# A change to a kernel

A Trainium2 kernel in raw Bass. Each change is traced through the code before it is run; then its result is given, and at the end why.

## The inputs

From the reference program:

~~~python
kernel_name = 'mk_xattn_ffn_d2_seqx_r8_13cc3f'
~~~

The reference program's inputs, by name, type and shape:

~~~text
x: float32 [16, 128, 256]
ctx_512: float32 [16, 128, 64]
L0_xattn_Wq: float32 [2048, 256]
L0_xattn_w_kc_q: float32 [16, 128, 192]
L0_xattn_w_kc_kv: float32 [16, 128, 64]
L0_xattn_W_qr: float32 [16, 192, 64]
L0_xattn_W_kr: float32 [16, 64, 64]
L0_xattn_Wo: float32 [256, 2048]
L0_ffn_gate_w: float32 [256, 8]
L0_ffn_fc1_w: float32 [8, 256, 256]
L0_ffn_fc1_b: float32 [8, 256]
L0_ffn_fc2_w: float32 [8, 256, 256]
L0_ffn_fc2_b: float32 [8, 256]
L0_ffn_alpha: float32 [8]
L1_xattn_Wq: float32 [256, 256]
L1_xattn_Wkv_expand: float32 [512, 64]
L1_xattn_Wout: float32 [256, 256]
L1_ffn_w_gate: float32 [704, 256]
L1_ffn_w_up: float32 [704, 256]
L1_ffn_w_down: float32 [256, 704]
L1_ffn_up_reorder_index: int32 [256]
L1_ffn_down_reorder_index: int32 [704]
~~~

## The kernel

This version passes the check below. Parts that the changes do not touch are left out, as marked.

~~~python
from contextlib import ExitStack
import numpy as np
import concourse.bass as bass
from concourse import mybir
ALU = mybir.AluOpType
ACT = mybir.ActivationFunctionType
AX = mybir.AxisListType
F32 = mybir.dt.float32
BF16 = mybir.dt.bfloat16
U32 = mybir.dt.uint32
F32R = mybir.dt.float32r
P = 128
NB = 16
D = 256
DC = D // P
DCTX = 64
H0, K0, DQ0, R0 = 16, 128, 192, 64
HALF = DQ0 // 2
NPAIR = H0 // 2
NE, TOPK = 8, 2
INTER = 256
IC = INTER // P
H1, HD1 = 16, 16
V1 = HD1 + 1
FF = 704
# ... lines 26 to 29 left out
GB = 2
GT = GB * P
NG = NB // GB
GB2 = 4
T2 = GB2 * P
NG2 = NB // GB2
SIGN_EXP = 0x7F800000
ROUND_FP8 = 1.5 * 2.0 ** 20
def build(nc, a, out):
    with ExitStack() as ctx:
        def sb(name, shape, dt=F32):
            return ctx.enter_context(nc.sbuf_tensor(name, shape, dt))
# ... lines 42 to 55 stand in the diff
        mv = sb("mv", [P, NB, 2])
        st6 = sb("st6", [P, NB, 6])
        rstd = sb("rstd", [P, NB])
        unread = sb("unread", [P, 1])
# ... lines 60 to 63 left out
        gatew = sb("gatew", [P, DC, NE])
        ropek_c = sb("ropek_c", [P, DCTX])
        ropek_s = sb("ropek_s", [P, DCTX])
# ... lines 67 to 85 stand in the diff
                v = region[0:parts, at:at + (n + 1) // 2].bitcast(BF16)
                v = v[:, 0:n]
            else:
                v = region[0:parts, at:at + n]
            names = "abcd"[:len(shape)]
            if len(shape) > 1:
# ... lines 92 to 106 stand in the diff
        qT = carve(raw, 12288, P, [2, GT])
        kvTg = carve(raw, 12800, P, [GT])
        prob = carve(raw, 13056, P, [2, 4, P])
        probT = carve(raw, 14080, P, [2, 4, P])
# ... lines 111 to 135 stand in the diff
        wout1 = carve(raw, 2048, P, [DC, D])
        vaug = carve(raw, 2560, P, [NB, H1, V1])
# ... lines 138 to 141 left out
        ctx3 = carve(raw, 13056, P, [D])
# ... lines 143 to 161 stand in the diff
        tm = carve(raw, 2816, P, [FF])
        qt = carve(raw, 3520, P, [2, FF], BF16)
        sxg = carve(raw, 4224, P, [4])
        st = carve(raw, 4228, P, [4, 2])
        ps = ctx.enter_context(nc.psum_tensor("ps", [P, 8, 512], F32))
        def bank(i):
            return ps[:, i, :]
        def bank16(i):
            return ps[:, i, :].bitcast(BF16)
        ld_x, ld_w, ld_c, ld_f = sem("ld_x"), sem("ld_w"), sem("ld_c"), sem("ld_f")
        ld_f1 = sem("ld_f1")
# ... lines 173 to 177 left out
        ln_stats, ln_rstd = sem("ln_stats"), sem("ln_rstd")
# ... lines 179 to 185 stand in the diff
        s_mm, s_max, s_exp = sem("s_mm"), sem("s_max"), sem("s_exp")
# ... lines 187 to 190 left out
        l_stats, l_rstd, l_xn, l_mm, l_out = (sem("l_stats"), sem("l_rstd"), sem("l_xn"), sem("l_mm"),
                                              sem("l_out"))
        g_mm, g_out = sem("g_mm"), sem("g_out")
        ld_2, ld_3, ld_i, ld_g = sem("ld_2"), sem("ld_3"), sem("ld_i"), sem("ld_g")
        ld_d = sem("ld_d")
        gate_exp, gate_max, comb_ready = sem("gate_exp"), sem("gate_max"), sem("comb_ready")
        h_mm, h_out, f_mm, f_acc, f_cp = sem("h_mm"), sem("h_out"), sem("f_mm"), sem("f_acc"), sem("f_cp")
        n_a, n_stats, n_eps, n_rstd, n_xn, n_mm, n_out = (sem("n_a"), sem("n_stats"), sem("n_eps"), sem("n_rstd"),
                                                          sem("n_xn"), sem("n_mm"), sem("n_out"))
        w3_ready, v3_mm, v3_out = sem("w3_ready"), sem("v3_mm"), sem("v3_out")
# ... lines 201 to 220 left out
        def wait(eng, s, v):
            if isinstance(v, int) and v <= 0:
                return
            eng.wait_ge(s, v)
# ... lines 225 to 237 left out
        def stage(g, i, lag, steps, groups=NG):
            if isinstance(g, int):
                f = g * steps + i - lag
                if f < 0 or f >= groups * steps:
                    return None
                return f // steps, f % steps
            back = -((i - lag) // steps)
            return g - back, (i - lag) % steps
        def pipeline(eng, groups, steps, body):
            for i in range(steps):
                body(0, i)
            with eng.Fori(1, groups) as g:
                for i in range(steps):
                    body(g, i)
            for i in range(steps):
                body(groups, i)
        B_LAG, S_LAG, T_LAG, O_LAG, U_LAG = 1, 2, 3, 4, 5
        Y_AT, L_AT, G_AT = 5, 6, 7
        STEPS2, BIAS_AT, LN_AT = NE + 2, NE, NE + 1
        STEPS3, NG3 = 16, 4
        S3, T3, O3, U3, Y3 = 4, 6, 8, 9, 10
        W_TURNS = 2 * DC * 2 + NF // 2
# ... lines 260 to 279 stand in the diff
            sp.dma_start(fc1, a["L0_ffn_fc1_w"]).then_inc(ld_f1, 16)
            sp.dma_start(fc2, a["L0_ffn_fc2_w"]).then_inc(ld_f1, 16)
            barrier(sp, 2)
            sp.dma_start(wd_n, a["L1_ffn_w_down"]).then_inc(ld_d, 16)
            for name, dst in (("before", before), ("L0_ffn_alpha", alpha), ("L0_ffn_fc1_b", fc1b),
# ... lines 285 to 291 stand in the diff
                sp.wait_ge(x5_done, (g + 1) * STEPS4)
# ... lines 293 to 315 stand in the diff
                at, n = (0, 512) if part == 0 else (512, FF - 512)
                cols = slice(j * FF + at, j * FF + at + n)
# ... lines 318 to 324 left out
        last_turn = (wd_hi[0:LAST_ROWS, NF - 1], wd_lo[0:LAST_ROWS, NF - 1], bank(7)[0:LAST_ROWS, D:2 * D])
# ... lines 326 to 366 stand in the diff
                    return
                grp, p = s
                f = NPAIR * grp + p
                wait(pe, q_scaled, 2 * f + h - 1)
# ... lines 371 to 379 stand in the diff
                if s is None:
# ... lines 381 to 391 left out
            def scores(g, i):
# ... lines 393 to 397 left out
                pe.wait_ge(b_out, f + 1)
# ... lines 399 to 406 stand in the diff
                last.then_inc(s_mm, 1)
# ... lines 408 to 449 left out
            def close_group(g, i):
# ... lines 451 to 471 left out
                if i == G_AT:
                    pe.wait_ge(l_out, grp + 1)
# ... lines 474 to 479 left out
            def body(g, i):
# ... lines 481 to 486 left out
                transpose_c(g, i)
# ... lines 488 to 502 stand in the diff
                        last = nc.tensor.transpose(bank(0)[0:NE, b * P:(b + 1) * P], combg[:, b, :], ident[:])
# ... lines 504 to 511 stand in the diff
                if s is None or s[1] > BIAS_AT:
# ... lines 513 to 519 stand in the diff
                    if e == BIAS_AT:
# ... lines 521 to 528 stand in the diff
                if s is None or i != LN_AT:
                    return
# ... lines 531 to 537 stand in the diff
                    for b in range(GB2):
                        last = nc.tensor.transpose(bank(2 + c)[:, b * P:(b + 1) * P],
                                                   xn4[:, b, c * P:(c + 1) * P], ident[:])
                last.then_inc(n_mm, 1)
            def body2(g, i):
                up(g, i)
                next_x(g, i)
# ... lines 545 to 558 stand in the diff
                if s is None or i % 8 > 2:
                    return
                grp, u = s[0], i % 8
                half = 2 * grp + i // 8
                wait(pe, pj_out, 3 * half + u)
                tok = bass.ds(half * GT, GT)
                for ct in range(DC):
                    o = bank(6)[:, ct * GT:(ct + 1) * GT]
                    if u == 2:
# ... lines 568 to 574 stand in the diff
                if s is None:
                    return
                grp, k = s
                f, half, b, w = STEPS3 * grp + k, 2 * grp + k // 8, k // 4 % 2, k % 4
                if k % 8 == 0:
                    pe.wait_ge(pj_out, 3 * half + 3)
# ... lines 581 to 721 left out
            pipeline(pe, NG4, STEPS4, body4)
        @block.scalar
# ... lines 724 to 735 stand in the diff
                if s is None:
# ... lines 737 to 746 left out
            def probs_out(g, i):
# ... lines 748 to 754 left out
                copy(probT[:, p % 2].rearrange("p k t -> p (k t)"), bank(TB)).then_inc(t_out, 1)
            def ctx_out(g, i):
# ... lines 757 to 764 left out
                copy(ctxhT[:, p, :], bank(MB)[:, 0:GT]).then_inc(u_out, 1)
            def close_group(g, i):
# ... lines 767 to 769 left out
                grp = s[0]
# ... lines 771 to 778 stand in the diff
                         bank(MB)[:, 0:GB * NE].rearrange("p (b e) -> p b e", b=GB)).then_inc(g_out, 1)
            def q_out(g, i):
# ... lines 781 to 787 left out
                copy(qT[:, p % 2, :], bank(BB)[:, 0:GT]).then_inc(b_out, 1)
            def group_kv(g, i):
# ... lines 790 to 794 left out
                copy(kvTg, kvT[:, bass.ds(grp * GT, GT)]).then_inc(kv_copied, 1)
            def body(g, i):
# ... lines 797 to 800 left out
                ctx_out(g, i)
# ... lines 802 to 807 stand in the diff
            def gelu(g, i):
                s = stage(g, i, 0, STEPS2, NG2)
# ... lines 810 to 814 left out
                if e == BIAS_AT:
                    wait(act, f_mm, n - NE)
                    copy(combT, bank(0)[0:NE, :]).then_inc(h_out, 1)
# ... lines 818 to 826 stand in the diff
                    return
# ... lines 828 to 841 stand in the diff
                    last = copy(vaug[:, 2 * n + b, :, 0:HD1],
                                bank(n % 8)[:, b * D:(b + 1) * D].rearrange("p (h d) -> p h d", h=H1))
                last.then_inc(v3_out, 1)
            def project(g, i):
# ... lines 846 to 849 left out
                half = 2 * grp + i // 8
                act.wait_ge(pj_mm, 3 * half + u + 1)
                wait(act, s3_mm, 8 * (half - 1))
                dst = k3[:, i // 8] if u == 2 else q3[:, i // 8, u]
                copy(dst.rearrange("p c t -> p (c t)"), bank(6)).then_inc(pj_out, 1)
# ... lines 855 to 920 left out
            def t_turned(g, i):
# ... lines 922 to 929 left out
                copy(qtT[0:LAST_ROWS, NF - 1, :],
                     bank16(5)[0:LAST_ROWS, (NF - 1) * P:NF * P]).then_inc(t5_out, 1)
# ... lines 932 to 938 left out
        def _(dve):
            V = nc.vector
            def step(ins):
                then_next(dve, ins, dve_step, "dve")
# ... lines 943 to 948 stand in the diff
            step(V.memset(veps[:], 0.0))
            for b in range(NB):
# ... lines 951 to 977 stand in the diff
# ... lines 978 to 986 left out
                V.tensor_tensor(t2[:, h, :], q, rs, ALU.mult).then_inc(q_scaled, 1)
# ... lines 988 to 998 left out
            def normalise(g, i):
# ... lines 1000 to 1007 left out
                V.reciprocal(rsum[:, p % 2, :], o[:, :, DCTX]).then_inc(norm_r, 1)
# ... lines 1009 to 1075 left out
            def accumulate(g, i):
# ... lines 1077 to 1081 left out
                dve.wait_ge(f_mm, n + 1)
# ... lines 1083 to 1093 left out
            def layernorm2(g, i):
# ... lines 1095 to 1098 left out
                wait_apart(dve, f_acc, (NE + 1) * (grp + 1))
# ... lines 1100 to 1107 left out
                for b in range(GB2):
                    last = V.tensor_scalar(xn4[:, b, :], x[:, bass.ds(grp * GB2 + b, 1), :]
# ... lines 1110 to 1115 stand in the diff
            def quantise_weights(q, part):
                k, w = (slice(3 * q, 3 * q + 3), wgu_n[:, 3 * q:3 * q + 3, :]) if q < 4 else \
# ... lines 1118 to 1134 left out
            def weights(g, i):
                if not isinstance(g, int) or g > 0 or i == 0:
                    return
                if i == 1:
                    dve.wait_ge(ld_g, 16 * 2 * NF)
# ... lines 1140 to 1143 left out
            def body2(g, i):
# ... lines 1145 to 1163 stand in the diff
                    return
# ... lines 1165 to 1179 left out
            def normalise3(g, i):
# ... lines 1181 to 1189 left out
                V.tensor_tensor(ctx3.rearrange("p (h d) -> p h d", h=H1), o[:, :, 0:HD1],
                                rsum3.unsqueeze(2).to_broadcast([P, H1, HD1]), ALU.mult).then_inc(o3_out, 1)
# ... lines 1192 to 1318 left out
        def _(pool):
            G = nc.gpsimd
            pool.wait_ge(ln_stats, 1)
            G.tensor_tensor(rstd[:], veps[:], mhalf[:], ALU.pow).then_inc(ln_rstd, 1)
            barrier(pool, 1)
            def add_rope(g, i, h):
# ... lines 1325 to 1331 left out
                for half in range(2):
                    lo, other = half * GT, (1 - half) * GT
# ... lines 1334 to 1336 left out
            def rsqrt_var(g, i):
# ... lines 1338 to 1341 left out
                wait(pool, l_stats, grp + 1)
# ... lines 1343 to 1352 stand in the diff
                s = stage(g, 0, 1, STEPS2, NG2)
                if s is None or i != 1:
                    return
                grp = s[0]
                wait(pool, n_stats, grp + 1)
                G.tensor_tensor(veps[:, 0:GB2], mv[:, 0:GB2, 1], epst[:, 0:GB2], ALU.add).then_inc(n_eps, 1)
                pool.wait_ge(n_eps, grp + 1)
                G.tensor_tensor(rstd[:, 0:GB2], veps[:, 0:GB2], mhalf[:, 0:GB2], ALU.pow).then_inc(n_rstd, 1)
            pool.wait_ge(ld_i, 32)
            for j, name in enumerate(("L1_ffn_w_gate", "L1_ffn_w_up")):
                for k, (at, n) in enumerate(FCH):
                    ix = idx_a[:, k:k + 1] if k < NF - 1 else idx_b[:]
                    if k == NF - 1:
                        pool.wait_ge(pad_set, 1)
# ... lines 1367 to 1373 stand in the diff
                if s is None or s[1] % 4 != 3:
# ... lines 1375 to 1377 left out
                G.tensor_tensor(ve5[:, 0:1], mv5[:, 1:2], epst[:, 0:1], ALU.add).then_inc(x5_eps, 1)
                pool.wait_ge(x5_eps, b + 1)
                G.tensor_tensor(ve5[:, 1:2], ve5[:, 0:1], mhalf[:, 0:1], ALU.pow).then_inc(x5_rstd, 1)
# ... lines 1381 to 1387 left out
def kernel(**inputs):
# ... lines 1389 to 1395 left out
    arr = {"x": c(w["x"].transpose(1, 0, 2)), "ctx": c(w["ctx_512"].transpose(1, 0, 2)),
           "ctxT": c(w["ctx_512"].reshape(NB * P, DCTX).T)}
# ... lines 1398 to 1405 stand in the diff
    arr["L0_ffn_fc2_w"] = c(w["L0_ffn_fc2_w"].reshape(NE, IC, P, D).transpose(2, 0, 1, 3))
# ... lines 1407 to 1421 left out
    two = (HALF, 2, GB, P)
# ... lines 1423 to 1438 left out
~~~

## The check

Each version is built for the chip and then run in the instruction-level simulator with its race detector on. The run must end, and the outputs must be finite and agree with the reference within bounds. A version can fail by a data race, a semaphore race, a deadlock, NaN or inf, wrong values, a read of memory that it has not written, or a refusal by the build. The simulator fills memory that was never written with NaN and refuses most reads of bytes that still belong to an earlier tile. The race detector takes semaphore waits and drains, with what follows from them, as order. Queue order serves between TensorE's matmuls and transposes, except in the row-tile case below; on another engine it does not order a compute instruction's write after an earlier compute instruction's read, whatever the distance. It also counts as data races, when nothing orders them, two engines on one PSUM bank and 32-partition quadrant, reads included; two matmuls from different row tiles of one tiling mode into one bank and quadrant; and two Pool instructions in which different Q7 cores both read or both write the same 16 partitions, the cores being counted from each operand's start partition. A wait on an engine's compute instruction covers its earlier compute instructions. Most reads of SBUF or PSUM bytes last written under another tensor's name are refused, padding included.

## Change 1, to the kernel above

~~~diff
--- before.py
+++ after.py
@@ -42,14 +42,8 @@
         def sem(name):
             return ctx.enter_context(nc.semaphore(name))
         x = sb("x", [P, NB, D])
-        xnT = sb("xnT", [P, 2, DC, NB * P])
-        raw = sb("raw", [P, 16384])
-        wc = sb("wc", [P, DC, H0, DQ0])
-        wc_flat = wc[:].rearrange("p c h q -> p (c h q)")
-        kvaug = sb("kvaug", [P, NB, DCTX + 1])
-        ctxT = sb("ctxT", [DCTX, NB * P])
-        rope_c = sb("rope_c", [HALF, 2, GB, P])
-        rope_s = sb("rope_s", [HALF, 2, GB, P])
+        xn_hi = sb("xn_hi", [P, DC, NB * P], F32R)
+        xn_lo = sb("xn_lo", [P, DC, NB * P], F32R)
         ident = sb("ident", [P, P])
         identb = sb("identb", [P, P], BF16)
         mask = sb("mask", [P, 4, P], BF16)
@@ -67,19 +61,34 @@
         NF = len(FCH)
         idx_a = sb("idx_a", [P, NF - 1], mybir.dt.int32)
         idx_b = sb("idx_b", [FCH[-1][1], 1], mybir.dt.int32)
-        with ExitStack() as early:
-            def sb_early(name, shape):
-                return early.enter_context(nc.sbuf_tensor(name, shape, F32))
-            wqk = sb_early("wqk", [HALF, H0, 2, R0])
-            wvo = sb_early("wvo", [P, NPAIR, D])
-            kvT = sb_early("kvT", [P, NB * P])
-            work = sb_early("work", [P, 7168])
+        arena = sb("arena", [P, 18976])
+        with ExitStack() as first:
+            def sb1(name, shape, dt=F32):
+                return first.enter_context(nc.sbuf_tensor(name, shape, dt))
+            wc_hi = sb1("wc_hi", [P, DC, H0, DQ0], F32R)
+            wc_lo = sb1("wc_lo", [P, DC, H0, DQ0], F32R)
+            wqk = sb1("wqk", [HALF, H0, 2, R0])
+            wvo = sb1("wvo", [P, NPAIR, D])
+            kvT = sb1("kvT", [P, NB * P])
+            kvaug = sb1("kvaug", [P, NB, DCTX + 1])
+            rope_c = sb1("rope_c", [HALF, 2, GB, P])
+            rope_s = sb1("rope_s", [HALF, 2, GB, P])
+        with ExitStack() as second:
+            def sb2(name, shape):
+                return second.enter_context(nc.sbuf_tensor(name, shape, F32R))
+            fc1_hi, fc1_lo = sb2("fc1_hi", [P, NE, DC, INTER]), sb2("fc1_lo", [P, NE, DC, INTER])
+            fc2_hi, fc2_lo = sb2("fc2_hi", [P, NE, IC, D]), sb2("fc2_lo", [P, NE, IC, D])
+            hT_hi, hT_lo = sb2("hT_hi", [P, 2, IC, T2]), sb2("hT_lo", [P, 2, IC, T2])
         wgu_hi = sb("wgu_hi", [P, DC, 2 * FF], F32R)
         wgu_lo = sb("wgu_lo", [P, DC, 2 * FF], F32R)
         wd_hi = sb("wd_hi", [P, NF, D], F32R)
         wd_lo = sb("wd_lo", [P, NF, D], F32R)
+        wqm_hi = sb("wqm_hi", [P, DC, DC, 2, P], F32R)
+        wqm_lo = sb("wqm_lo", [P, DC, DC, 2, P], F32R)
         qxT = sb("qxT", [P, 2, DC, P], F32R)
         qtT = sb("qtT", [P, NF, P], F32R)
+        ctxT = sb("ctxT", [DCTX, NB * P])
+        late = sb("late", [P, 2600])
         def carve(region, at, parts, shape, dt=F32):
             n = int(np.prod(shape))
             if dt == BF16:
@@ -92,15 +101,15 @@
                 v = v.rearrange(f"p ({' '.join(names)}) -> p {' '.join(names)}",
                                 **{k: s for k, s in zip(names[1:], shape[1:])})
             return v
+        raw = arena
         r_wq = carve(raw, 0, P, [H0, D])
         r_wkcq = carve(raw, 4096, P, [H0, DQ0])
-        r_wqrT = carve(raw, 7168, R0, [H0, DQ0])
-        r_wkrT = carve(raw, 10240, R0, [H0, DCTX])
-        r_wkckv = carve(raw, 11264, P, [H0, DCTX])
-        r_woT = carve(raw, 12288, P, [H0, D])
-        xn_all = carve(work, 0, P, [NB, D])
-        ctx_n = carve(work, 4096, P, [NB, DCTX])
-        kvd = carve(work, 5120, P, [NB, 2, DCTX])
+        r_wqrT = carve(raw, 7168, P, [NPAIR, DQ0])
+        r_wkrT = carve(raw, 8704, P, [NPAIR, DCTX])
+        r_wkckv = carve(raw, 9216, P, [H0, DCTX])
+        r_woT = carve(raw, 10240, P, [H0, D])
+        xn_all = carve(raw, 14336, P, [NB // 2, D])
+        kvd = carve(raw, 16384, P, [NB, 2, DCTX])
         t1 = carve(raw, 8192, HALF, [2, 512])
         t2 = carve(raw, 9216, HALF, [2, 512])
         roped = carve(raw, 10240, HALF, [2, 2, 512])
@@ -111,25 +120,25 @@
         ctxh = carve(raw, 15104, P, [2, GB, P])
         nmax = carve(raw, 15616, P, [2, 4])
         rsum = carve(raw, 15624, P, [2, 4])
-        xn2 = carve(work, 0, P, [GB, D])
-        ctxhT = carve(work, 512, P, [NPAIR, GT])
-        xgT = carve(work, 2560, P, [DC, GT])
+        xn2 = carve(raw, 15632, P, [GB, D])
+        ctxhT = carve(raw, 16144, P, [NPAIR, GT])
+        xgT = carve(raw, 18192, P, [DC, GT])
         fc1 = carve(raw, 0, P, [NE, DC, INTER])
         fc2 = carve(raw, 4096, P, [NE, IC, D])
-        hT = carve(raw, 8192, P, [2, IC, T2])
-        xn4 = carve(raw, 10240, P, [GB2, D])
-        combT = carve(raw, 11264, NE, [T2])
-        combg = carve(raw, 11776, P, [GB2, NE])
-        expl = carve(work, 0, P, [NB, NE])
-        above = carve(work, 128, P, [NB, NE, NE])
-        tied = carve(work, 1152, P, [NB, NE, NE])
-        rank = carve(work, 2176, P, [NB, NE])
-        lmax = carve(work, 2304, P, [NB])
-        comb = carve(work, 2432, P, [NB, NE])
-        before = carve(work, 2560, P, [NE, NE])
-        alpha = carve(work, 2624, P, [NE])
-        fc1b = carve(work, 2632, P, [NE, IC])
-        fc2b = carve(work, 2656, NE, [D])
+        hT = carve(raw, 8192, P, [IC, T2])
+        xn4 = carve(raw, 9216, P, [GB2, D])
+        combT = carve(raw, 10240, NE, [T2])
+        combg = carve(raw, 10752, P, [GB2, NE])
+        expl = carve(raw, 10784, P, [NB, NE])
+        above = carve(raw, 10912, P, [NB, NE, NE])
+        tied = carve(raw, 11936, P, [NB, NE, NE])
+        rank = carve(raw, 12960, P, [NB, NE])
+        lmax = carve(raw, 13088, P, [NB])
+        comb = carve(raw, 13104, P, [NB, NE])
+        before = carve(raw, 13232, P, [NE, NE])
+        alpha = carve(raw, 13296, P, [NE])
+        fc1b = carve(raw, 13304, P, [NE, IC])
+        fc2b = carve(raw, 13320, NE, [D])
         wq1 = carve(raw, 0, P, [DC, D])
         wqm = carve(raw, 512, P, [DC, DC, 2, P])
         wkv1 = carve(raw, 1536, DCTX, [2 * D])
@@ -143,19 +152,19 @@
         ctx3T = carve(raw, 13312, P, [DC, P])
         nmax3 = carve(raw, 13568, P, [4, 4])
         rsum3 = carve(raw, 13584, P, [H1])
-        qx_all = carve(raw, 13604, P, [NB, D], BF16)
-        xn5 = carve(raw, 15652, P, [D])
-        m5 = carve(raw, 15908, P, [D])
-        sx_all = carve(raw, 16164, P, [NB])
-        st5 = carve(raw, 16180, P, [6])
-        mv5 = carve(raw, 16186, P, [2])
-        ve5 = carve(raw, 16188, P, [2])
-        s5 = carve(raw, 16190, P, [2])
-        wgu_n = carve(wc_flat, 0, P, [2 * NF, D])
-        wd_n = carve(wc_flat, 3072, P, [DC, FF])
-        wm = carve(wc_flat, 4480, P, [3 * D])
-        ws = carve(wc_flat, 5248, P, [2 * NF + DC])
-        wr = carve(wc_flat, 5264, P, [2 * NF + DC])
+        qx_all = carve(late, 0, P, [NB, D], BF16)
+        xn5 = carve(late, 2048, P, [D])
+        m5 = carve(late, 2304, P, [D])
+        sx_all = carve(late, 2560, P, [NB])
+        st5 = carve(late, 2576, P, [6])
+        mv5 = carve(late, 2582, P, [2])
+        ve5 = carve(late, 2584, P, [2])
+        s5 = carve(late, 2586, P, [2])
+        wgu_n = carve(raw, 13700, P, [2 * NF, D])
+        wd_n = carve(raw, 16772, P, [DC, FF])
+        wm = carve(raw, 18180, P, [3 * D])
+        ws = carve(raw, 18948, P, [2 * NF + DC])
+        wr = carve(raw, 18962, P, [2 * NF + DC])
         tsl = carve(raw, 0, P, [FF])
         tt = carve(raw, 704, P, [FF])
         tv = carve(raw, 1408, P, [2, FF])
@@ -179,7 +188,11 @@
         kv_ready = sem("kv_ready")
         xn_ready = sem("xn_ready")
         norm_r, ln_a = sem("norm_r"), sem("ln_a")
-        prep_mm, prep_act, prep_dve = sem("prep_mm"), sem("prep_act"), sem("prep_dve")
+        prep_mm, prep_hi, prep_lo, prep_whole = sem("prep_mm"), sem("prep_hi"), sem("prep_lo"), sem("prep_whole")
+        ld_ctx, ld_w2, l_lo = sem("ld_ctx"), sem("ld_w2"), sem("l_lo")
+        h_hi = sem("h_hi")
+        fc_hi, fc_lo, h_lo, n_hi, wqm_set, wqm_split = (sem("fc_hi"), sem("fc_lo"), sem("h_lo"), sem("n_hi"),
+                                                        sem("wqm_set"), sem("wqm_split"))
         q_mm, q_scaled, q_roped = sem("q_mm"), sem("q_scaled"), sem("q_roped")
         b_mm, b_out = sem("b_mm"), sem("b_out")
         kv_copied = sem("kv_copied")
@@ -260,20 +273,17 @@
         STEPS4, NG4 = 4, 4
         GU4, Q4, Y4 = 1, 2, 3
         QB, BB, SB, TB, OB, MB = (0, 1), 2, 3, 5, 6, 7
-        CONSTS = [("ctx", ctx_n), ("ctxT", ctxT[:]), ("ropek_c", ropek_c[:]), ("ropek_s", ropek_s[:]),
-                  ("ident", ident[:]), ("rope_c", rope_c[:]), ("rope_s", rope_s[:]),
-                  ("L0_ffn_gate_w", gatew[:]), ("identb", identb[:]), ("mask", mask[:])]
-        N_CONST = len(CONSTS)
+        FIRST = [("ctx", kvaug[:, :, 0:DCTX]), ("ropek_c", ropek_c[:]), ("ropek_s", ropek_s[:]), ("ident", ident[:])]
+        WEIGHTS2 = [("L0_xattn_W_qr", r_wqrT), ("L0_xattn_W_kr", r_wkrT), ("L0_xattn_w_kc_kv", r_wkckv),
+                    ("L0_xattn_Wo", r_woT)]
+        CONSTS = [("rope_c", rope_c[:]), ("rope_s", rope_s[:]), ("L0_ffn_gate_w", gatew[:]),
+                  ("identb", identb[:]), ("mask", mask[:])]
         block = ctx.enter_context(nc.Block())
         @block.sync
         def _(sp):
             sp.dma_start(x[:], a["x"]).then_inc(ld_x, 16)
             sp.dma_start(r_wq, a["L0_xattn_Wq"]).then_inc(ld_w, 16)
             sp.dma_start(r_wkcq, a["L0_xattn_w_kc_q"]).then_inc(ld_w, 16)
-            sp.dma_start(r_wqrT, a["L0_xattn_W_qr"]).then_inc(ld_w, 16)
-            sp.dma_start(r_wkrT, a["L0_xattn_W_kr"]).then_inc(ld_w, 16)
-            sp.dma_start(r_wkckv, a["L0_xattn_w_kc_kv"]).then_inc(ld_w, 16)
-            sp.dma_start(r_woT, a["L0_xattn_Wo"]).then_inc(ld_w, 16)
             sp.dma_start(idx_a[:], a["idx_a"]).then_inc(ld_i, 16)
             sp.dma_start(idx_b[:], a["idx_b"]).then_inc(ld_i, 16)
             barrier(sp, 1)
@@ -285,7 +295,7 @@
                               ("L0_ffn_fc2_b", fc2b)):
                 sp.dma_start(dst, a[name]).then_inc(ld_2, 16)
             barrier(sp, 3)
-            for name, dst in (("L1_xattn_Wq", wq1), ("L1_xattn_Wkv", wkv1), ("L1_xattn_Wout", wout1)):
+            for name, dst in (("L1_xattn_Wq", wq1), ("L1_xattn_Wkv", wkv1), ("L1_xattn_Wout", wout1), ("ctxT", ctxT[:])):
                 sp.dma_start(dst, a[name]).then_inc(ld_3, 16)
             barrier(sp, 4)
             with sp.Fori(0, NG4) as g:
@@ -293,23 +303,26 @@
                 sp.dma_start(out[:, bass.ds(g * STEPS4, STEPS4), :],
                              x[:, bass.ds(g * STEPS4, STEPS4), :]).then_inc(stored, 16)
             sp.wait_ge(stored, 16 * NG4)
-        PREP_WC, PREP_QK, PREP_VO, PREP_KV, PREP_LN = H0, H0 // 4, NPAIR // 2, NB // 4, NB // 2
-        PREP = PREP_WC + PREP_QK + PREP_VO + PREP_KV + PREP_LN
+        PREP = ([("x", g) for g in range(NB // 4)] + [("wc", h) for h in range(H0)]
+                + [("x", g) for g in range(NB // 4, NB // 2)] + [("qk", n) for n in range(H0 // 4)]
+                + [("vo", n) for n in range(NPAIR // 2)] + [("kv", n) for n in range(NB // 4)])
+        def is_split(n):
+            return PREP[n][0] in ("x", "wc")
+        def uses(n, split):
+            return sum(is_split(m) == split for m in range(n + 1))
         def prep_out(n):
             b = bank(n % 8)
-            if n < PREP_WC:
-                return b[:, 0:DC * DQ0].rearrange("p (c q) -> p c q", c=DC), wc[:, :, n, :]
-            n -= PREP_WC
-            if n < PREP_QK:
-                return (b[0:HALF, :].rearrange("p (h a d) -> p h a d", h=4, a=2), wqk[:, 4 * n:4 * n + 4])
-            n -= PREP_QK
-            if n < PREP_VO:
-                return b.rearrange("p (h o) -> p h o", h=2), wvo[:, 2 * n:2 * n + 2, :]
-            n -= PREP_VO
-            if n < PREP_KV:
-                return b, kvT[:, 512 * n:512 * n + 512]
-            n -= PREP_KV
-            return (b.rearrange("p (c t) -> p c t", c=DC), xnT[:, 1, :, GT * n:GT * n + GT])
+            kind, m = PREP[n]
+            if kind == "wc":
+                return (b[:, 0:DC * DQ0].rearrange("p (c q) -> p c q", c=DC), wc_hi[:, :, m, :], wc_lo[:, :, m, :])
+            if kind == "x":
+                t = slice(GT * m, GT * m + GT)
+                return b.rearrange("p (c t) -> p c t", c=DC), xn_hi[:, :, t], xn_lo[:, :, t]
+            if kind == "qk":
+                return b[0:HALF, :].rearrange("p (h a d) -> p h a d", h=4, a=2), wqk[:, 4 * m:4 * m + 4], None
+            if kind == "vo":
+                return b.rearrange("p (h o) -> p h o", h=2), wvo[:, 2 * m:2 * m + 2, :], None
+            return b, kvT[:, 512 * m:512 * m + 512], None
         def turned(u):
             if u < 4 * DC:
                 j, hc, part = u // 4, u // 2 % DC, u % 2
@@ -326,41 +339,48 @@
         @block.tensor
         def _(pe):
             mm = nc.tensor.matmul
-            pe.wait_ge(ld_c, 16 * N_CONST)
-            pe.wait_ge(ld_w, 16 * 6)
-            for n in range(PREP):
+            def mm3(o, w_hi, w_lo, m_hi, m_lo, start, stop):
+                mm(o, w_hi, m_lo, start=start, stop=False)
+                mm(o, w_lo, m_hi, start=False, stop=False)
+                return mm(o, w_hi, m_hi, start=False, stop=stop)
+            pe.wait_ge(ld_ctx, 16 * len(FIRST))
+            for n, (kind, m) in enumerate(PREP):
                 if n >= 8:
-                    pe.wait_ge(prep_dve if n % 2 else prep_act, (n - 8) // 2 + 1)
-                to, _ = prep_out(n)
-                if n < PREP_WC:
-                    for c in range(DC):
-                        last = mm(to[:, c, :], r_wq[:, n, c * P:(c + 1) * P], r_wkcq[:, n, :])
-                elif n < PREP_WC + PREP_QK:
-                    for k in range(4):
-                        h = 4 * (n - PREP_WC) + k
-                        for half in range(2):
-                            last = mm(to[:, k, half, :], r_wqrT[:, h, half * HALF:(half + 1) * HALF],
-                                      r_wkrT[:, h, :])
-                elif n < PREP_WC + PREP_QK + PREP_VO:
-                    for k in range(2):
-                        for odd in range(2):
-                            h = 4 * (n - PREP_WC - PREP_QK) + 2 * k + odd
-                            last = mm(to[64 * odd:64 * odd + 64, k, :], r_wkckv[:, h, :], r_woT[:, h, :])
-                elif n < PREP - PREP_LN:
-                    for k in range(4):
-                        b = 4 * (n - PREP_WC - PREP_QK - PREP_VO) + k
-                        pe.wait_ge(kv_ready, 2)
-                        last = nc.tensor.transpose(to[:, k * P:(k + 1) * P],
-                                                   kvd[:, b].rearrange("p a d -> p (a d)"), ident[:])
-                else:
-                    g = n - (PREP - PREP_LN)
-                    pe.wait_ge(xn_ready, GB * (g + 1))
+                    split = is_split(n - 8)
+                    pe.wait_ge(prep_lo if split else prep_whole, uses(n - 8, split))
+                to = prep_out(n)[0]
+                if kind == "x":
+                    pe.wait_ge(xn_ready, GB * (m + 1))
                     for k in range(GB):
                         for c in range(DC):
                             last = nc.tensor.transpose(to[:, c, k * P:(k + 1) * P],
-                                                       xn_all[:, GB * g + k, c * P:(c + 1) * P], ident[:])
+                                                       xn_all[:, (GB * m + k) % (NB // 2), c * P:(c + 1) * P],
+                                                       ident[:])
+                elif kind == "wc":
+                    pe.wait_ge(ld_w, 32)
+                    for c in range(DC):
+                        last = mm(to[:, c, :], r_wq[:, m, c * P:(c + 1) * P], r_wkcq[:, m, :])
+                elif kind == "qk":
+                    pe.wait_ge(ld_w2, 16 * len(WEIGHTS2))
+                    for k in range(4):
+                        h = 4 * m + k
+                        r = slice(64 * (h % 2), 64 * (h % 2) + 64)
+                        for half in range(2):
+                            last = mm(to[:, k, half, :], r_wqrT[r, h // 2, half * HALF:(half + 1) * HALF],
+                                      r_wkrT[r, h // 2, :])
+                elif kind == "vo":
+                    for k in range(2):
+                        for odd in range(2):
+                            h = 4 * m + 2 * k + odd
+                            last = mm(to[64 * odd:64 * odd + 64, k, :], r_wkckv[:, h, :], r_woT[:, h, :])
+                else:
+                    pe.wait_ge(kv_ready, 2)
+                    for k in range(4):
+                        last = nc.tensor.transpose(to[:, k * P:(k + 1) * P],
+                                                   kvd[:, 4 * m + k].rearrange("p a d -> p (a d)"), ident[:])
                 last.then_inc(prep_mm, 1)
             barrier(pe, 1)
+            pe.wait_ge(ld_c, 16 * len(CONSTS))
             def query(g, i, h):
                 s = stage(g, i, 0, NPAIR)
                 if s is None:
@@ -371,9 +391,10 @@
                 o = bank(QB[h])[0:HALF, :]
                 for half in range(2):
                     for c in range(DC):
-                        last = mm(o[:, half * GT:(half + 1) * GT],
-                                  wc[:, c, 2 * p + h, half * HALF:(half + 1) * HALF],
-                                  xnT[:, 1, c, bass.ds(grp * GT, GT)], start=(c == 0), stop=(c == DC - 1))
+                        w = (c, 2 * p + h, slice(half * HALF, (half + 1) * HALF))
+                        tok = bass.ds(grp * GT, GT)
+                        last = mm3(o[:, half * GT:(half + 1) * GT], wc_hi[:, *w], wc_lo[:, *w],
+                                   xn_hi[:, c, tok], xn_lo[:, c, tok], c == 0, c == DC - 1)
                 last.then_inc(q_mm, 1)
             def to_rank(g, i):
                 s = stage(g, i, B_LAG, NPAIR)
@@ -399,8 +420,8 @@
                 if p == 0:
                     pe.wait_ge(kv_copied, grp + 1)
                 wait(pe, s_exp, f)
-                for h in range(2):
-                    for b in range(GB):
+                for b in range(GB):
+                    for h in range(2):
                         last = mm(bank(SB + h)[:, b * P:(b + 1) * P],
                                   qT[64 * h:64 * h + 64, p % 2, b * P:(b + 1) * P],
                                   kvTg[64 * h:64 * h + 64, b * P:(b + 1) * P])
@@ -488,15 +509,20 @@
                 to_rank(g, i)
             pipeline(pe, NG, NPAIR, body)
             barrier(pe, 2)
-            pe.wait_ge(ld_f1, 32)
             pe.wait_ge(ld_2, 64)
             def up(g, i):
                 s = stage(g, i, 0, STEPS2, NG2)
                 if s is None or i > BIAS_AT:
                     return
                 grp, e = s
-                n = (NE + 1) * grp + e
-                wait(pe, h_out, n if e < 2 else n - 1)
+                if e == 0:
+                    wait(pe, h_out, grp)
+                elif e == 1:
+                    wait(pe, n_out, grp)
+                else:
+                    pe.wait_ge(h_hi, IC * (NE * grp + e - 1))
+                if isinstance(g, int) and e < NE:
+                    pe.wait_ge(fc_lo, e + 1)
                 if e == BIAS_AT:
                     pe.wait_ge(f_cp, grp + 1)
                     for b in range(GB2):
@@ -504,8 +530,9 @@
                 else:
                     for m in range(IC):
                         for c in range(DC):
-                            last = mm(bank(2 * (e % 2) + m), fc1[:, e, c, m * P:(m + 1) * P],
-                                      xnT[:, 0, c, bass.ds(grp * T2, T2)], start=(c == 0), stop=(c == DC - 1))
+                            w, tok = (e, c, slice(m * P, (m + 1) * P)), bass.ds(grp * T2, T2)
+                            last = mm3(bank(2 * (e % 2) + m), fc1_hi[:, *w], fc1_lo[:, *w],
+                                       xn_hi[:, c, tok], xn_lo[:, c, tok], c == 0, c == DC - 1)
                 last.then_inc(h_mm, 1)
             def down(g, i):
                 s = stage(g, i, 1, STEPS2, NG2)
@@ -513,7 +540,10 @@
                     return
                 grp, e = s
                 n = (NE + 1) * grp + e
-                pe.wait_ge(h_out, n + 1)
+                if e == BIAS_AT:
+                    pe.wait_ge(h_out, grp + 1)
+                else:
+                    pe.wait_ge(h_lo, IC * (NE * grp + e + 1))
                 wait(pe, f_acc, n - (0 if e == 0 else 1))
                 for b in range(GB2):
                     o = bank(4 + 2 * (e % 2) + b // 2)[:, (b % 2) * D:(b % 2 + 1) * D]
@@ -521,8 +551,9 @@
                         last = mm(o, combT[:, b * P:(b + 1) * P], fc2b)
                     else:
                         for m in range(IC):
-                            last = mm(o, hT[:, e % 2, m, b * P:(b + 1) * P], fc2[:, e, m, :],
-                                      start=(m == 0), stop=(m == IC - 1))
+                            h = (e % 2, m, slice(b * P, (b + 1) * P))
+                            last = mm3(o, hT_hi[:, *h], hT_lo[:, *h], fc2_hi[:, e, m, :], fc2_lo[:, e, m, :],
+                                       m == 0, m == IC - 1)
                 last.then_inc(f_mm, 1)
             def next_x(g, i):
                 s = stage(g, 0, 1, STEPS2, NG2)
@@ -531,7 +562,7 @@
                 grp = s[0]
                 pe.wait_ge(n_xn, grp + 1)
                 if not isinstance(g, int) or g < NG2:
-                    pe.wait_ge(h_out, (NE + 1) * (grp + 1) + NE)
+                    pe.wait_ge(h_hi, IC * NE * (grp + 2))
                 else:
                     pe.wait_ge(n_out, grp)
                 for c in range(DC):
@@ -545,14 +576,14 @@
                 down(g, i)
             pipeline(pe, NG2, STEPS2, body2)
             barrier(pe, 3)
-            pe.wait_ge(ld_3, 48)
+            pe.wait_ge(ld_3, 64)
             for n in range(NB // 2):
                 wait(pe, v3_out, n - 7)
                 for b in range(2):
                     last = mm(bank(n % 8)[:, b * D:(b + 1) * D], ctxT[:, (2 * n + b) * P:(2 * n + b + 1) * P],
                               wkv1[:, D:2 * D])
                 last.then_inc(v3_mm, 1)
-            pe.wait_ge(w3_ready, 1)
+            pe.wait_ge(wqm_split, 2)
             pe.wait_ge(v3_out, NB // 2)
             def project(g, i):
                 s = stage(g, i, 0, STEPS3, NG3)
@@ -568,7 +599,8 @@
                         last = mm(o, wkv1[:, ct * P:(ct + 1) * P], ctxT[:, tok])
                     else:
                         for c in range(DC):
-                            last = mm(o, wqm[:, c, ct, u, :], xnT[:, 1, c, tok], start=(c == 0), stop=(c == DC - 1))
+                            last = mm3(o, wqm_hi[:, c, ct, u, :], wqm_lo[:, c, ct, u, :],
+                                       xn_hi[:, c, tok], xn_lo[:, c, tok], c == 0, c == DC - 1)
                 last.then_inc(pj_mm, 1)
             def scores3(g, i):
                 s = stage(g, i, S3, STEPS3, NG3)
@@ -724,12 +756,16 @@
         def _(act):
             def copy(o, i):
                 return nc.scalar.activation(o, i, ACT.Copy)
+            for name, dst in FIRST:
+                act.dma_start(dst, a[name]).then_inc(ld_ctx, 16)
+            for name, dst in WEIGHTS2:
+                act.dma_start(dst, a[name]).then_inc(ld_w2, 16)
             for name, dst in CONSTS:
                 act.dma_start(dst, a[name]).then_inc(ld_c, 16)
-            for n in range(0, PREP, 2):
+            for n in range(len(PREP)):
                 act.wait_ge(prep_mm, n + 1)
-                src, dst = prep_out(n)
-                copy(dst, src).then_inc(prep_act, 1)
+                src, dst, _ = prep_out(n)
+                copy(dst, src).then_inc(prep_hi if is_split(n) else prep_whole, 1)
             barrier(act, 1)
             def exps(g, i):
                 s = stage(g, i, S_LAG, NPAIR)
@@ -771,8 +807,9 @@
                 if i == L_AT:
                     act.wait_ge(l_mm, grp + 1)
                     src = bank(MB).rearrange("p (c t) -> p c t", c=DC)
+                    wait(act, l_lo, grp)
                     copy(xgT[:, :, :], src)
-                    copy(xnT[:, 0, :, bass.ds(grp * GT, GT)], src).then_inc(l_out, 1)
+                    copy(xn_hi[:, :, bass.ds(grp * GT, GT)], src).then_inc(l_out, 1)
                 if i == G_AT:
                     act.wait_ge(g_mm, grp + 1)
                     copy(logits[:, bass.ds(grp * GB, GB), :],
@@ -802,6 +839,12 @@
                 q_out(g, i)
             pipeline(act, NG, NPAIR, body)
             barrier(act, 2)
+            def split_expert(e):
+                if e < NE:
+                    copy(fc1_hi[:, e], fc1[:, e])
+                    copy(fc2_hi[:, e], fc2[:, e]).then_inc(fc_hi, 1)
+            act.wait_ge(ld_f1, 32)
+            split_expert(0)
             act.wait_ge(gate_max, 1)
             nc.scalar.activation(expl, expl, ACT.Exp).then_inc(gate_exp, 1)
             act.wait_ge(ld_2, 64)
@@ -818,9 +861,12 @@
                     return
                 wait(act, f_mm, n - 1 if e >= 2 else n - 2)
                 for m in range(IC):
-                    last = nc.scalar.activation(hT[:, e % 2, m, :], bank(2 * (e % 2) + m), ACT.Gelu,
-                                                bias=fc1b[:, e, m:m + 1])
-                last.then_inc(h_out, 1)
+                    wait(act, h_lo, IC * (NE * grp + e - 1) + m + 1)
+                    nc.scalar.activation(hT[:, m, :], bank(2 * (e % 2) + m), ACT.Gelu, bias=fc1b[:, e, m:m + 1])
+                    nc.scalar.activation(hT_hi[:, e % 2, m, :], bank(2 * (e % 2) + m), ACT.Gelu,
+                                                bias=fc1b[:, e, m:m + 1]).then_inc(h_hi, 1)
+                if isinstance(g, int):
+                    split_expert(e + 1)
             def next_x(g, i):
                 s = stage(g, 0, 1, STEPS2, NG2)
                 if s is None or i != LN_AT:
@@ -828,14 +874,16 @@
                 grp = s[0]
                 act.wait_ge(n_mm, grp + 1)
                 for c in range(DC):
-                    last = copy(xnT[:, 1, c, bass.ds(grp * T2, T2)], bank(2 + c))
-                last.then_inc(n_out, 1)
+                    last = copy(xn_hi[:, c, bass.ds(grp * T2, T2)], bank(2 + c))
+                last.then_inc(n_hi, 1)
             def body2(g, i):
                 gelu(g, i)
                 next_x(g, i)
             pipeline(act, NG2, STEPS2, body2)
             barrier(act, 3)
             act.wait_ge(w3_ready, 1)
+            act.wait_ge(wqm_set, 1)
+            copy(wqm_hi[:], wqm).then_inc(wqm_split, 1)
             for n in range(NB // 2):
                 act.wait_ge(v3_mm, n + 1)
                 for b in range(2):
@@ -943,6 +991,17 @@
             V.memset(mhalf[:], -0.5)
             V.memset(epst[:], LN_EPS)
             V.memset(kvaug[:, :, DCTX:DCTX + 1], 1.0)
+            dve.wait_ge(ld_ctx, 16 * len(FIRST))
+            hc = DCTX // 2
+            kv, tmp = kvaug[:, :, 0:DCTX], kvd[:, :, 1, :]
+            V.tensor_tensor(tmp[:, :, 0:hc], kv[:, :, hc:DCTX],
+                            ropek_s[:, 0:hc].unsqueeze(1).to_broadcast([P, NB, hc]), ALU.mult)
+            step(V.tensor_tensor(tmp[:, :, hc:DCTX], kv[:, :, 0:hc],
+                                 ropek_s[:, hc:DCTX].unsqueeze(1).to_broadcast([P, NB, hc]), ALU.mult))
+            step(V.tensor_tensor(kv, kv, ropek_c[:].unsqueeze(1).to_broadcast([P, NB, DCTX]), ALU.mult))
+            step(V.tensor_tensor(kv, kv, tmp, ALU.add))
+            V.tensor_copy(kvd[:, :, 0, :], kv).then_inc(kv_ready, 1)
+            V.tensor_copy(kvd[:, :, 1, :], kv).then_inc(kv_ready, 1)
             dve.wait_ge(ld_x, 16)
             for b in range(NB):
                 V.bn_stats(st6[:, b, :], x[:, b, :])
@@ -951,27 +1010,21 @@
                 last = V.bn_aggr(mv[:, b, :], st6[:, b, :])
             step(last)
             V.tensor_scalar(veps[:], mv[:, :, 1], LN_EPS, None, ALU.add).then_inc(ln_stats, 1)
-            dve.wait_ge(ld_c, 16 * N_CONST)
-            hc = DCTX // 2
-            cb = ropek_c[:].unsqueeze(1).to_broadcast([P, NB, DCTX])
-            tmp = kvd[:, :, 1, :]
-            V.tensor_tensor(kvaug[:, :, 0:DCTX], ctx_n, cb, ALU.mult)
-            V.tensor_tensor(tmp[:, :, 0:hc], ctx_n[:, :, hc:DCTX],
-                            ropek_s[:, 0:hc].unsqueeze(1).to_broadcast([P, NB, hc]), ALU.mult)
-            step(V.tensor_tensor(tmp[:, :, hc:DCTX], ctx_n[:, :, 0:hc],
-                                 ropek_s[:, hc:DCTX].unsqueeze(1).to_broadcast([P, NB, hc]), ALU.mult))
-            step(V.tensor_tensor(kvaug[:, :, 0:DCTX], kvaug[:, :, 0:DCTX], tmp, ALU.add))
-            V.tensor_copy(kvd[:, :, 0, :], kvaug[:, :, 0:DCTX]).then_inc(kv_ready, 1)
-            V.tensor_copy(kvd[:, :, 1, :], kvaug[:, :, 0:DCTX]).then_inc(kv_ready, 1)
             dve.wait_ge(ln_rstd, 1)
-            for b in range(NB):
-                V.tensor_scalar(xn_all[:, b, :], x[:, b, :], mv[:, b, 0:1], rstd[:, b:b + 1],
-                                ALU.subtract, ALU.mult).then_inc(xn_ready, 1)
-            for n in range(1, PREP, 2):
-                dve.wait_ge(prep_mm, n + 1)
-                src, dst = prep_out(n)
-                V.tensor_copy(dst, src).then_inc(prep_dve, 1)
+            def normalise_half(first):
+                for b in range(first, first + NB // 2):
+                    V.tensor_scalar(xn_all[:, b % (NB // 2), :], x[:, b, :], mv[:, b, 0:1], rstd[:, b:b + 1],
+                                    ALU.subtract, ALU.mult).then_inc(xn_ready, 1)
+            normalise_half(0)
+            dve.wait_ge(prep_mm, NB // 4)
+            normalise_half(NB // 2)
+            for n in range(len(PREP)):
+                if is_split(n):
+                    dve.wait_ge(prep_hi, uses(n, True))
+                    src, hi, lo = prep_out(n)
+                    V.tensor_tensor(lo, src, hi.bitcast(F32), ALU.subtract).then_inc(prep_lo, 1)
             barrier(dve, 1)
+            dve.wait_ge(ld_c, 16 * len(CONSTS))
             rc = rope_c[:].rearrange("p a b t -> p (a b t)")
             rs = rope_s[:].rearrange("p a b t -> p (a b t)")
             def rope(g, i, h):
@@ -1110,6 +1163,15 @@
                                            .rearrange("p a d -> p (a d)"), mv[:, b, 0:1], rstd[:, b:b + 1],
                                            ALU.subtract, ALU.mult)
                 last.then_inc(n_xn, 1)
+            def next_x_lo(g, i):
+                s = stage(g, 0, 1, STEPS2, NG2)
+                if s is None or i != LN_AT:
+                    return
+                tok = bass.ds(s[0] * T2, T2)
+                dve.wait_ge(n_hi, s[0] + 1)
+                for c in range(DC):
+                    last = V.tensor_tensor(xn_lo[:, c, tok], bank(2 + c), xn_hi[:, c, tok].bitcast(F32), ALU.subtract)
+                last.then_inc(n_out, 1)
             for j in range(2):
                 last = V.memset(wgu_n[LAST_ROWS:P, NF * j + NF - 1, :], 1.0)
             last.then_inc(pad_set, 1)
@@ -1145,19 +1207,22 @@
                 group_comb(g, i)
                 layernorm2(g, i)
                 accumulate(g, i)
+                next_x_lo(g, i)
                 weights(g, i)
             pipeline(dve, NG2, STEPS2, body2)
             barrier(dve, 3)
-            V.memset(vaug, 1.0)
+            V.memset(vaug, 1.0).then_inc(w3_ready, 1)
             step(V.memset(wqm, 0.0))
-            dve.wait_ge(ld_3, 48)
+            dve.wait_ge(ld_3, 64)
             for c in range(DC):
                 for ct in range(DC):
                     for e in range(2):
                         pick = wqm[:, c, ct, e, :].rearrange("p (w e d) -> p w e d", w=4, e=2)[:, :, e, :]
                         src = wq1[:, c, ct * P:(ct + 1) * P].rearrange("p (w e d) -> p w e d", w=4, e=2)[:, :, e, :]
                         last = V.tensor_scalar(pick, src, float(HD1) ** -0.5, None, ALU.mult)
-            last.then_inc(w3_ready, 1)
+            last.then_inc(wqm_set, 1)
+            dve.wait_ge(wqm_split, 1)
+            V.tensor_tensor(wqm_lo[:], wqm, wqm_hi[:].bitcast(F32), ALU.subtract).then_inc(wqm_split, 1)
             def row_max3(g, i):
                 s = stage(g, i, S3, STEPS3, NG3)
                 if s is None:
@@ -1343,10 +1408,18 @@
                 G.tensor_tensor(veps[:, 0:GB], mv[:, 0:GB, 1], epst[:, 0:GB], ALU.add).then_inc(pool_step, 1)
                 pool.wait_ge(pool_step, grp + 1)
                 G.tensor_tensor(rstd[:, 0:GB], veps[:, 0:GB], mhalf[:, 0:GB], ALU.pow).then_inc(l_rstd, 1)
+            def x_lo(g, i):
+                s = stage(g, 0, 1, NPAIR)
+                if s is None or i != G_AT:
+                    return
+                tok = bass.ds(s[0] * GT, GT)
+                wait(pool, l_out, s[0] + 1)
+                G.tensor_tensor(xn_lo[:, :, tok], xgT, xn_hi[:, :, tok].bitcast(F32), ALU.subtract).then_inc(l_lo, 1)
             def body(g, i):
                 add_rope(g, i, 0)
                 rsqrt_var(g, i)
                 add_rope(g, i, 1)
+                x_lo(g, i)
             pipeline(pool, NG, NPAIR, body)
             barrier(pool, 2)
             def rsqrt2(g, i):
@@ -1367,7 +1440,29 @@
                     G.indirect_dma_start(
                         out=wgu_n[0:n, NF * j + k, :], out_offset=None, in_=a[name],
                         in_offset=bass.IndirectOffsetOnAxis(ap=ix.bitcast(U32), axis=0)).then_inc(ld_g, 16)
-            pipeline(pool, NG2, STEPS2, rsqrt2)
+            def expert_lo(e):
+                if e < NE:
+                    pool.wait_ge(fc_hi, e + 1)
+                    G.tensor_tensor(fc1_lo[:, e], fc1[:, e], fc1_hi[:, e].bitcast(F32), ALU.subtract)
+                    G.tensor_tensor(fc2_lo[:, e], fc2[:, e], fc2_hi[:, e].bitcast(F32), ALU.subtract).then_inc(fc_lo, 1)
+            def activations_lo(g, i):
+                s = stage(g, i, 0, STEPS2, NG2)
+                if s is None or i >= NE:
+                    return
+                grp, e = s
+                n = (NE + 1) * grp + e
+                wait(pool, f_mm, n - 1 if e >= 2 else n - 2)
+                for m in range(IC):
+                    pool.wait_ge(h_hi, IC * (NE * grp + e) + m + 1)
+                    G.tensor_tensor(hT_lo[:, e % 2, m, :], hT[:, m, :], hT_hi[:, e % 2, m, :].bitcast(F32),
+                                    ALU.subtract).then_inc(h_lo, 1)
+                if isinstance(g, int):
+                    expert_lo(e + 1)
+            def body2(g, i):
+                activations_lo(g, i)
+                rsqrt2(g, i)
+            expert_lo(0)
+            pipeline(pool, NG2, STEPS2, body2)
             barrier(pool, 3)
             def rsqrt_x(g, i):
                 s = stage(g, i, Y3, STEPS3, NG3)
@@ -1398,8 +1493,9 @@
     arr["L0_xattn_Wq"] = c(w["L0_xattn_Wq"].reshape(H0, K0, D).transpose(1, 0, 2))
     arr["L0_xattn_w_kc_q"] = c(w["L0_xattn_w_kc_q"].transpose(1, 0, 2))
     arr["L0_xattn_w_kc_kv"] = c(w["L0_xattn_w_kc_kv"].transpose(1, 0, 2))
-    arr["L0_xattn_W_qr"] = c(w["L0_xattn_W_qr"].transpose(2, 0, 1))
-    arr["L0_xattn_W_kr"] = c(w["L0_xattn_W_kr"].transpose(2, 0, 1))
+    def two_heads(m):
+        return c(m.reshape(NPAIR, 2, m.shape[1], R0).transpose(1, 3, 0, 2).reshape(2 * R0, NPAIR, m.shape[1]))
+    arr["L0_xattn_W_qr"], arr["L0_xattn_W_kr"] = two_heads(w["L0_xattn_W_qr"]), two_heads(w["L0_xattn_W_kr"])
     arr["L0_xattn_Wo"] = c(w["L0_xattn_Wo"].reshape(D, H0, K0).transpose(2, 1, 0))
     arr["L0_ffn_gate_w"] = chunks(w["L0_ffn_gate_w"])
     arr["L0_ffn_fc1_w"] = c(w["L0_ffn_fc1_w"].reshape(NE, DC, P, INTER).transpose(2, 0, 1, 3))
~~~

### Trace

1. The hunks, in order.
   - Buffers: `xnT`, `wc` and `work` go. `xn_hi/xn_lo`, `arena`, `late`, `wqm_hi/lo` and two ExitStack groups (`first`, `second`) come, and the carve offsets move to `arena`.
   - `r_wqrT` and `r_wkrT` become `[128, NPAIR, ...]`, two heads stacked on partitions.
   - New semaphores: `prep_hi/lo/whole`, `ld_ctx`, `ld_w2`, `l_lo`, `h_hi`, `h_lo`, `fc_hi/lo`, `n_hi`, `wqm_set/split`.
   - The DMAs are regrouped, `ctxT` loads under `ld_3`, and PREP is reordered into x, wc, x, qk, vo, kv.
   - PE: `mm3` in query, up, down and project; the qk step slices partitions by head; `scores` swaps its loops.
   - ACT, DVE and Pool: split writers for each hi/lo pair.
   - Host: `two_heads`.

2. Space. Is there room?
   - `x`, `xn_hi`, `xn_lo`: 3 × 16384 = 49152 B. `arena`: 75904 B.
   - `first`: 49152 + 8192 × 3 + 4160 + 4096 = 81984 B. `second`: 65536 + 16384 = 81920 B.
   - The names allocated after both groups, with NF = 6: 22528 + 12288 + 8192 + 2048 + 3072 + 8192 + 10400 = 66720 B.
   - The largest overlapping group is 81984, giving 207040 B. Printed small tensors (ident 512, identb 256, mask 1024, mv 128, st6 384, gatew 64, ropek 512, rstd, unread, indices) add about 2970, near 210010 B.
   - The Trainium skill's SBUF page leaves about 208 KiB = 212992 B. Some small tensors are declared on left-out lines, so the exact total is open, but nothing printed exceeds the limit.

3. Overlays in the arena. `r_woT` ends at 10240 + 4096 = 14336, where `xn_all` starts; it ends at 16384, where `kvd` starts, ending at 18432. `wr` ends at 18962 + 14 = 18976, exactly the arena. `wgu_n` starts at 13700, above `rsum3` (13584 + 16 = 13600). `fc1_hi` is written after `barrier(act, 2)`; `ctxT`, over the same group bytes, is loaded after `barrier(sp, 3)`. These places are disjoint or separated by barriers.

4. PREP handshakes. Bank n%8 is reused after `pe.wait_ge(prep_lo if split else prep_whole, uses(n - 8, split))`. At n = 8, item 0 is split and the wait is prep_lo >= 1. DVE gives that after `prep_hi` 1, so ACT's read and DVE's read of one bank never overlap. For `xn_all`, the second half waits `prep_mm` NB // 4 = 4, which is the four x groups of 8 blocks. DVE reaches its prep loop after both halves, with PE able to run n = 0..7 meanwhile, so no cycle arises.

5. The qk items. Item m runs k = 0..3 with h = 4m + k and
   `r = slice(64 * (h % 2), 64 * (h % 2) + 64)`, then
   `mm(to[:, k, half, :], r_wqrT[r, h // 2, ...], r_wkrT[r, h // 2, :])`.
   For m = 0, k = 0: both operands start at partition 0, K = 64, M = 96, and the output is columns 0..127 of the bank, partitions 0..95. For k = 1: both operands start at partition 64, with the output in columns 128..255 of the same bank and the same partitions 0..95.

6. Are those two matmuls in different row tiles? The TensorE page says the tile row follows from where the stationary and moving operands start in SBUF. Starts of 0 and 64 with K = 64 are two row tiles, (0,0) and (64,0), of one tiling mode. The column tile is the same, because both outputs start at partition 0.

7. Does any wait stand between them? The only waits are `pe.wait_ge(ld_w2, 16 * len(WEIGHTS2))`, repeated once per item, and the bank-reuse wait, both before the k loop. Only the last matmul carries `last.then_inc(prep_mm, 1)`. So k = 0, half 1 and k = 1, half 0 go back to back from different row tiles into one bank, quadrants 0 to 2. The columns are disjoint, but the PSUM page says different row tiles cannot access one bank at once, that such pairs raise a collision, and that software must order them. Queue order does not serve across row tiles of one tiling mode in one bank and quadrant under the check. The removed `r_wqrT` had `R0` partitions starting at 0 for every head, so all its qk matmuls were in one row tile. This pair is therefore unordered, for every qk item (m = 0..3), on each k boundary.

8. The other matmul changes, for the same rule. `scores` now alternates h for each b: h = 0 writes bank SB = 3 and h = 1 writes bank 4, so different row tiles reach different banks. The `vo` items use K = 128 with column tiles 0 and 64, one row tile only. `mm3` keeps K = 128.

9. FFN splits. `up` at e >= 2 waits `h_hi >= IC * (NE*grp + e - 1)`, which covers expert e-2's two gelu reads of banks 2*(e%2)+m. The single-buffered `hT[:, m]` is guarded by `wait(act, h_lo, IC*(NE*grp + e - 1) + m + 1)`: at grp 0, e = 1, m = 0 the value is 1, Pool's subtraction of expert 0's m = 0. In group 0 `down` waits `h_lo` 2*(e+1). For the last bias turn `h_out` counts one per group. These close.

10. Other split pairs. `x_lo` reads `xgT` after `l_out`, and ACT rewrites `xgT` only after `wait(act, l_lo, grp)`. `next_x_lo` reads banks 2 and 3 after `n_hi`, and PE's next use waits `n_out`. `wqm_lo` follows `wqm_split` 1, and PE waits 2. Pool's new operands are all SBUF, so its lack of PSUM access is respected.

11. Weighing. Space is tight but not shown to overflow, the semaphore counts agree, and values keep the hi/lo algebra. The qk matmuls of step 7 meet the row-tile rule on every schedule, in the preparation phase. The forecast is that the race detector reports a PSUM bank conflict between two TensorE writes.

Verdict before the run: it fails with a data race (chance of passing: 6 in 100).

### Result

The version failed with a data race.

~~~text
PsumBankConflict: PSUM bank conflict (core 0): PE WRITE(ps) and the earlier PE WRITE(ps) both use PSUM bank 0, partitions 0-31, and nothing orders them: the earlier instruction is PE instruction #66 and engine PE is only synchronized with PE instructions through #42. PSUM collision: two Tensor Engine matmuls from different row tiles (stationary operands at SBUF partitions 0 and 64, tiling mode 64x128) write the same PSUM bank quadrant (partitions 0-95 and 0-95) without ordering. The PE array runs different row tiles of one tiling mode concurrently; on trn2 this is NRT error 1004 (PSUM_COLLISION) at 4 or more fp32 columns per matmul and silently wrong sums at 1-2 columns.
Prior Instruction I-208 :  PE Matmult out=[dt.float32@ps_set+64:[[4096, 96], [1, 64]]] in=[dt.float32@arena_set+8704:[[18976, 64], [1, 64]], dt.float32@arena_set+7264:[[18976, 64], [1, 96]]] start_tensor_calc=True stop_tensor_calc=True tile_size=(64, 128) tile_position=(0, 0) 
Current Instruction I-209 :  PE Matmult out=[dt.float32@ps_set+128:[[4096, 96], [1, 64]]] in=[dt.float32@arena_set+1223168:[[18976, 64], [1, 64]], dt.float32@arena_set+1221632:[[18976, 64], [1, 96]]] start_tensor_calc=True stop_tensor_calc=True tile_size=(64, 128) tile_position=(64, 0) 
  Fil
~~~

## Trying a fix

Step 7 found the row-tile fault: I-208 reads `r_wqrT`/`r_wkrT` at partition 0, I-209 at 64, both in bank 0. Each item needs one row tile. Step 9 missed another: `wait(pe, n_out, grp)` at `e == 1` precedes the `next_x` transposes producing that count, a deadlock at group 1.

~~~diff
--- before.py
+++ after.py
@@ -364,9 +364,9 @@
                     pe.wait_ge(ld_w2, 16 * len(WEIGHTS2))
                     for k in range(4):
-                        h = 4 * m + k
-                        r = slice(64 * (h % 2), 64 * (h % 2) + 64)
+                        pair = 4 * (m // 2) + k
+                        r = slice(64 * (m % 2), 64 * (m % 2) + 64)
                         for half in range(2):
-                            last = mm(to[:, k, half, :], r_wqrT[r, h // 2, half * HALF:(half + 1) * HALF],
-                                      r_wkrT[r, h // 2, :])
+                            last = mm(to[:, k, half, :], r_wqrT[r, pair, half * HALF:(half + 1) * HALF],
+                                      r_wkrT[r, pair, :])
                 elif kind == "vo":
                     for k in range(2):
@@ -519,5 +519,5 @@
                     wait(pe, h_out, grp)
                 elif e == 1:
-                    wait(pe, n_out, grp)
+                    wait(pe, n_out, grp - 1)
                 else:
                     pe.wait_ge(h_hi, IC * (NE * grp + e - 1))
@@ -1495,5 +1495,6 @@
     arr["L0_xattn_w_kc_kv"] = c(w["L0_xattn_w_kc_kv"].transpose(1, 0, 2))
     def two_heads(m):
-        return c(m.reshape(NPAIR, 2, m.shape[1], R0).transpose(1, 3, 0, 2).reshape(2 * R0, NPAIR, m.shape[1]))
+        return c(m.reshape(H0 // 8, 2, 4, m.shape[1], R0).transpose(1, 4, 0, 2, 3)
+                 .reshape(2 * R0, NPAIR, m.shape[1]))
     arr["L0_xattn_W_qr"], arr["L0_xattn_W_kr"] = two_heads(w["L0_xattn_W_qr"]), two_heads(w["L0_xattn_W_kr"])
     arr["L0_xattn_Wo"] = c(w["L0_xattn_Wo"].reshape(D, H0, K0).transpose(2, 1, 0))
~~~

Each qk item now keeps one row tile in its bank, and the host packing puts heads 8j+4e+k at half e, column 4j+k, so `wqk` keeps its order and space is unchanged. At `e == 1`, `grp - 1` counts the last finished `next_x_lo`; for group 1, the `h_out` wait at `e == 0` already orders expert 7's reads. The risk is a wrong packing index or a further fault on left-out lines; passing is more likely than not. Chance of passing: 77 in 100.

The patched version passed the check.

The run confirms that the collision is gone, that the build finishes and that the outputs agree with the reference, so the host packing and the kernel's indices match. The patched version was not run on a chip. The patch cures the collision and keeps the 128-partition operands; only the pairing of adjacent heads is given up, for blocks of four. The `grp - 1` hunk was not tested alone, and no run showed the deadlock itself.

## Why change 1 failed

The rule comes from the Trainium skill's PSUM page and the message: different row tiles may not access one bank at the same time. In the passing kernel `r_wqrT` had `R0` partitions starting at 0 for every head, so these matmuls shared one row tile.

A chip would be harmed by the collision: the skill page measured error 1004 at four or more fp32 columns, and each matmul here writes 64.

The second rule is that a wait must not ask for an increment that depends on later work of the waiting engine. In group `g` the last finished `next_x_lo` is that of iteration `g - 1`, which brings `n_out` to `g - 1`. Before the change `up` at e = 1 waited on `h_out`, whose increments did not depend on this iteration's `next_x`.

The trace in hindsight. The forecast was right. Steps 5 to 7 decided it, down to the pair later reported.

Step 11 is false in "the semaphore counts agree". In group 1, `up` at e = 1 waits `n_out` >= 1. The first increment comes from `next_x_lo` at g = 1, i = 9. It needs `n_hi`, then `n_mm`, which PE issues only at its own i = 9, after that wait. The code thus holds a deadlock later than the collision. No run showed it, since the failing run stopped at the collision and the patched version waits for `grp - 1`. Step 9 is false in "These close" for the same reason, since it closed `up` without testing e = 1. Step 10 took the `n_out` wait as a guard without counting it.

Step 2 left its space total open over left-out declarations; the run shows that the build accepted the kernel.

To carry over. When operands are repacked so that heads sit on different partition halves, check whether matmuls with different operand start partitions write one PSUM bank and quadrant with no wait between. For a new wait inside a pipelined loop, count its increments at the first trip where its value is above zero.
